# A change to a kernel

A Trainium2 kernel in Tile for eight cores. Each change is traced through the code before it is run; then its result is given, and at the end why.

## The inputs

From the reference program:

~~~python
kernel_name = 'mk_conv_seq_d1_conv_nchw512_r2_243efe'
_drawn_inputs = setup_float32
def setup_float32(seed: int=0):
    np.random.seed(seed)
    _w = jnp.asarray
    def _rec_inputs():
        import jax
        import jax.numpy as jnp
        _gk = jax.random.key(0)
        x = -9.26e-05 + 0.9999 * jax.random.normal(jax.random.fold_in(_gk, 1), (32, 256, 48, 48), jnp.float32)
        return x
    x = _rec_inputs()
    def _L0_conv_setup():
        import jax, jax.numpy as jnp
        import numpy as np
        G = 32
        EPS = 1e-05
        N_ITER = 10
        def isqrt_newton_schulz(A, num_iters):
            B, dim, _ = A.shape
            normA = jnp.linalg.norm(A.reshape(B, -1), axis=1)[:, None, None]
            Y = A / normA
            I = jnp.eye(dim, dtype=A.dtype)[None]
            Z = jnp.broadcast_to(I, A.shape)
            for _ in range(num_iters):
                T = 0.5 * (3.0 * I - Z @ Y)
                Y = Y @ T
                Z = T @ Z
            return Z / jnp.sqrt(normA)
        key = jax.random.key(0)
        kx, kw, kb = jax.random.split(key, 3)
        x = jax.random.normal(kx, (32, 256, 48, 48), dtype=jnp.float32)
        weight1 = jnp.eye(G, dtype=jnp.float32)[None] + 0.01 * jax.random.normal(kw, (1, G, G), dtype=jnp.float32)
        bias1 = 0.01 * jax.random.normal(kb, (1, G, 1), dtype=jnp.float32)
        return {'x': x, 'weight1': weight1, 'bias1': bias1}
    _L0_conv_all = _L0_conv_setup()
    _L0_conv_in = {k: v for k, v in _L0_conv_all.items() if k in ('weight1', 'bias1')}
    del _L0_conv_all
    return {'x': x, 'L0_conv_weight1': _L0_conv_in['weight1'], 'L0_conv_bias1': _L0_conv_in['bias1']}
def setup_float32(seed=0):
    import zlib
    import numpy as np
    out = dict(_drawn_inputs(seed))
    spreads = {}
    factors = {'L0_conv_bias1': 5.583}
    for name, (base, spread) in spreads.items():
        noise = np.random.default_rng([zlib.crc32(name.encode()), seed]).standard_normal(out[name].shape)
        drawn = base * np.exp(spread * noise) if base else spread * noise
        out[name] = jnp.asarray(drawn.astype(out[name].dtype))
    for name, factor in factors.items():
        out[name] = (out[name] * factor).astype(out[name].dtype)
    return out
def setup_inputs():
    return {k: jnp.asarray(v).astype(jnp.bfloat16) for k, v in setup_float32(0).items()}
~~~

## The kernel

This version passes the check below.

~~~python
import numpy as np
import concourse.bass as bass
from concourse import mybir
from concourse.libnrt import PhysicalAddress
from concourse.replica_groups import get_dma_mask_from_physical
BF = mybir.dt.bfloat16
F32 = mybir.dt.float32
ALU = mybir.AluOpType
ACT = mybir.ActivationFunctionType
ENG = mybir.EngineType
G = 32
HW = 48 * 48
NT = 18
NS = 4
M = 8 * HW
EPS = 1e-5
N_ITER = 10
XS = 34
def input_shard_spec():
    return {"x": (("core_a", "core_b", "hbm"), None, None, None)}
def _tables():
    p = np.arange(128)
    same_g = (p[:, None] % G == p[None, :] % G).astype(np.float32)
    eye32 = np.eye(128, 32, dtype=np.float32)
    parts = {
        "nfold": -same_g[:, :G] / M,
        "sel": same_g[:, :G],
        "eye": eye32,
        "neps": -EPS * eye32,
        "one": np.ones((128, 32)),
        "nine": 9.0 * eye32,
        "neg3": -3.0 * eye32,
        "fold": same_g / M,
    }
    off, cols, o = {}, [], 0
    for k, v in parts.items():
        off[k] = (o, v.shape[1])
        cols.append(v.astype(np.float32))
        o += v.shape[1]
    return np.concatenate(cols, axis=1), off
def kernel(tc, ins, outs):
    nc = tc.nc
    x, w1, b1 = ins["x"], ins["L0_conv_weight1"], ins["L0_conv_bias1"]
    out = outs[0]
    tab_np, off = _tables()
    tab_d = nc.inline_tensor(tab_np, name="tab")
    R = slice(0, 32)
    with (
        tc.sbuf_pool(name="res", bufs=1) as res,
        tc.sbuf_pool(name="wk", bufs=2) as wk,
        tc.psum_pool(name="pb", bufs=4) as pb,
        tc.psum_pool(name="pg", bufs=1) as pg,
        tc.psum_pool(name="ps", bufs=3) as ps,
    ):
        recv = res.tile([128, 28, HW], BF, name="recv")
        X = [[res.tile([128, HW], BF, name=f"x{s}_{h}") for h in range(2)] for s in range(NS)]
        tab = res.tile([128, tab_np.shape[1]], F32, name="tab_sb")
        ident = res.tile([128, 128], BF, name="ident_sb")
        w_sb = res.tile([32, 32], BF, name="w_sb")
        wt_sb = res.tile([32, 32], BF, name="wt_sb")
        u0 = res.tile([32, 32], F32, name="u0")
        u03 = res.tile([32, 32], F32, name="u03")
        b_sb = res.tile([128, 1], BF, name="b_sb")
        bias = res.tile([128, 1], F32, name="bias")
        zero = res.tile([128, 512], BF, name="zero")
        xts = [res.tile([128, 2 * NT * 4, XS], BF, name=f"xt{i}") for i in range(2)]
        def T(name, rows=slice(0, 128)):
            o, n = off[name]
            return tab[rows, o : o + n]
        def load(s, h, lo, hi, eng):
            eng.dma_start(
                out=X[s][h][:, lo:hi], in_=x[s, h * 128 : (h + 1) * 128].rearrange("p a b -> p (a b)")[:, lo:hi]
            )
        def big():
            return pb.tile([128, 512], F32, name="big")
        def warm(n):
            wm = big()
            nc.tensor.matmul(wm[0:32, 0:n], lhsT=zero[:, 0:32], rhs=zero[:, 0:n], start=True, stop=True)
        def fill(f, n=512):
            for r in range(4):
                c = (r + 1) % 4
                nc.tensor.matmul(
                    f[32 * c : 32 * c + 32, 0:n],
                    lhsT=zero[32 * r : 32 * r + 32, 0:32],
                    rhs=zero[32 * r : 32 * r + 32, 0:n],
                    start=True,
                    stop=True,
                    tile_position=(32 * r, 32 * c),
                )
        def gram(s, cuts, dve):
            xt = xts[s % 2]
            g = pg.tile([128, 33], F32, name="gram")
            n = 0
            def turn(h, a, d, b):
                o = h * NT
                nc.vector.transpose(
                    xt[:, 4 * (o + a) : 4 * (o + d), 0:32], X[s][h][:, a * 128 : d * 128].rearrange("p (b c) -> p b c", c=32)
                )
                for lo in range(d, b, 4):
                    hi = min(lo + 4, b)
                    tp = big()
                    for t in range(lo, hi):
                        for j in range(4):
                            p = t * 128 + 32 * j
                            nc.tensor.matmul(
                                tp[32 * j : 32 * j + 32, (t - lo) * 128 : (t - lo + 1) * 128],
                                lhsT=X[s][h][:, p : p + 32],
                                rhs=ident[:],
                                start=True,
                                stop=True,
                            )
                    nc.scalar.copy(
                        xt[:, 4 * (o + lo) : 4 * (o + hi), 0:32], tp[:, 0 : (hi - lo) * 128].rearrange("p (b c) -> p b c", c=32)
                    )
            def mul(h, a, d, b):
                nonlocal n
                for u in range(h * NT + a, h * NT + b):
                    for k in range(4):
                        nc.tensor.matmul(
                            g[32 * k : 32 * k + 32, :],
                            lhsT=xt[:, 4 * u + k, 0:32],
                            rhs=xt[:, 4 * u + k, 0:33],
                            start=(n == 0),
                            stop=(n == 2 * NT - 1),
                        )
                    n += 1
            pieces = [(h, a, a + d, b) for (a, b), d in zip(zip(cuts, cuts[1:]), dve) for h in range(2)]
            for i, p in enumerate(pieces):
                turn(*p)
                if s == 0 and i != 2 and i != 3:
                    warm(256 if i < 2 else 512)
                if i > 1:
                    mul(*pieces[i - 2])
            for p in pieces[-2:]:
                mul(*p)
            return g
        def cov(s, g):
            c_ps = ps.tile([32, 32], F32, name="sm")
            nc.tensor.matmul(c_ps[:], lhsT=T("eye", R), rhs=T("neps", R), start=True, stop=False)
            gs = wk.tile([128, 33], F32, name="gs")
            nc.vector.tensor_copy(gs[:], g[:])
            sc = gs[:, 32:33]
            r_ps = ps.tile([1, 32], F32, name="sm")
            nc.tensor.matmul(r_ps[:], lhsT=sc, rhs=T("sel"), start=True, stop=True)
            nc.tensor.matmul(c_ps[:], lhsT=T("nfold"), rhs=gs[:, 0:32], start=False, stop=False)
            if s == 0:
                warm(256)
                nc.vector.transpose(wt_sb[:], w_sb[:])
                nc.vector.tensor_copy(u0[:], wt_sb[:])
            rp = wk.tile([1, 32], F32, name="rp")
            nc.vector.tensor_scalar(rp[:], r_ps[:], 1.0 / M, None, ALU.mult)
            nc.tensor.matmul(c_ps[:], lhsT=rp[:], rhs=rp[:], start=False, stop=True)
            if s == 0:
                nc.vector.tensor_scalar(u03[:], u0[:], 3.0, None, ALU.mult)
            return c_ps, sc
        def mean_sum(sc):
            m_ps = ps.tile([128, 1], F32, name="sm")
            nc.tensor.matmul(m_ps[:], lhsT=T("fold"), rhs=sc, start=True, stop=True)
            return m_ps
        def chain(s, c_ps, sc):
            sq = wk.tile([32, 32], F32, name="sq")
            rs = wk.tile([32, 1], F32, name="rs")
            A = wk.tile([32, 32], F32, name="A")
            nc.vector.tensor_scalar(A[:], c_ps[:], -1.0, None, ALU.mult)
            nc.vector.scalar_tensor_tensor(sq[:], A[:], 1.0, A[:], ALU.mult, ALU.mult, accum_out=rs[:])
            F = None
            if s == 0:
                F = big()
                fill(F)
            aa = ps.tile([32, 32], F32, name="sm")
            nc.tensor.matmul(aa[:], lhsT=A[:], rhs=A[:], start=True, stop=True)
            q_ps = ps.tile([32, 1], F32, name="sm")
            nc.tensor.matmul(q_ps[:], lhsT=T("one", R), rhs=rs[:], start=True, stop=True)
            m_ps = mean_sum(sc)
            if s == 0:
                fill(F)
                fill(F)
            rq = wk.tile([32, 1], F32, name="rq")
            nc.vector.reciprocal(rq[:], q_ps[:])
            rn4 = wk.tile([32, 1], F32, name="rn4")
            nc.scalar.activation(rn4[:], rq[:], ACT.Sqrt, scale=0.0625)
            rn = wk.tile([32, 1], F32, name="rn")
            nc.scalar.activation(rn[:], rq[:], ACT.Sqrt)
            mc = wk.tile([128, 1], F32, name="mc")
            nc.scalar.mul(mc[:], m_ps[:], -1.0)
            W = wk.tile([32, 32], F32, name="W")
            nc.vector.tensor_scalar(W[:], aa[:], rq[:], None, ALU.mult)
            p2 = ps.tile([32, 32], F32, name="sm")
            nc.tensor.matmul(p2[:], lhsT=T("nine", R), rhs=A[:], start=True, stop=False)
            nc.tensor.matmul(p2[:], lhsT=A[:], rhs=W[:], start=False, stop=True)
            A2 = wk.tile([32, 32], F32, name="A2")
            nc.vector.tensor_scalar(A2[:], W[:], -1.5, None, ALU.mult)
            if s == 0:
                fill(F)
            cf = wk.tile([32, 1], F32, name="cf")
            nc.scalar.activation(cf[:], rn[:], ACT.Sqrt, scale=0.25**N_ITER)
            u_ps = ps.tile([32, 32], F32, name="sm")
            nc.tensor.matmul(u_ps[:], lhsT=A[:], rhs=u0[:], start=True, stop=True)
            P = wk.tile([32, 32], F32, name="P")
            nc.vector.scalar_tensor_tensor(P[:], p2[:], rn4[:], A2[:], ALU.mult, ALU.add)
            U = wk.tile([32, 32], F32, name="U")
            nc.vector.scalar_tensor_tensor(U[:], u_ps[:], rn[:], u03[:], ALU.mult, ALU.subtract)
            cpos = 0
            if s == 0:
                nc.gpsimd.tensor_copy(bias[:], b_sb[:])
                fill(F)
            for k in range(1, N_ITER - 1):
                last = k == N_ITER - 2
                p1 = ps.tile([32, 32], F32, name="sm")
                nc.tensor.matmul(p1[:], lhsT=P[:], rhs=P[:], start=True, stop=True)
                p2 = ps.tile([32, 32], F32, name="sm")
                nc.tensor.matmul(p2[:], lhsT=T("nine", R), rhs=P[:], start=True, stop=False)
                if s == 0:
                    fill(F)
                W = wk.tile([32, 32], F32, name="W")
                nc.vector.scalar_tensor_tensor(W[:], P[:], -6.0, p1[:], ALU.mult, ALU.add)
                u_ps = ps.tile([32, 32], F32, name="sm")
                nc.tensor.matmul(u_ps[:], lhsT=T("neg3", R), rhs=U[:], start=True, stop=False)
                nc.tensor.matmul(u_ps[:], lhsT=P[:], rhs=U[:], start=False, stop=True)
                nc.tensor.matmul(p2[:], lhsT=P[:], rhs=W[:], start=False, stop=True)
                if s == 0:
                    fill(F)
                U = wk.tile([32, 32], F32, name="U")
                if last:
                    nc.scalar.mul(U[:], u_ps[:], cf[:])
                else:
                    nc.scalar.copy(U[:], u_ps[:])
                    if s == 0 and cpos < 2 * HW:
                        h, lo = divmod(cpos, HW)
                        v = X[0][h][:, lo : lo + HW // 3]
                        nc.scalar.activation(v, v, ACT.Identity, bias=mc[:])
                        cpos += HW // 3
                Pn = wk.tile([32, 32], F32, name="P")
                nc.vector.tensor_scalar(Pn[:], p2[:], 0.25, None, ALU.mult)
                P = Pn
            return P, U, mc
        def apply(s, P, U, mc):
            f_ps = ps.tile([128, 32], F32, name="sm")
            for k in range(4):
                nc.tensor.matmul(f_ps[32 * k : 32 * k + 32, :], lhsT=T("neg3", R), rhs=U[:], start=True, stop=False)
            for k in range(4):
                nc.tensor.matmul(f_ps[32 * k : 32 * k + 32, :], lhsT=P[:], rhs=U[:], start=False, stop=True)
            W = wk.tile([128, 32], BF, name="AT")
            nc.vector.tensor_copy(W[:], f_ps[:])
            def mix(dst, src, start=True, stop=True):
                for k in range(4):
                    q = slice(32 * k, 32 * k + 32)
                    nc.tensor.matmul(dst[q], lhsT=W[q, :], rhs=src[q], start=start, stop=stop, tile_position=(32 * k, 32 * k))
            be = bias
            if s:
                mh = wk.tile([128, 2], BF, name="mh")
                nc.scalar.copy(mh[:, 0:1], mc[:])
                nc.vector.tensor_tensor(mh[:, 1:2], mc[:], mh[:, 0:1], ALU.subtract)
                b_ps = ps.tile([128, 1], F32, name="sm")
                mix(b_ps[:], mh[:, 0:1], stop=False)
                mix(b_ps[:], mh[:, 1:2], start=False)
                be = wk.tile([128, 1], F32, name="be")
                nc.vector.tensor_tensor(be[:], bias[:], b_ps[:], ALU.add)
            i = 0
            for h in range(2):
                ed = [0, 256, 512, 1024, 1536, 2048, HW] if s == 0 and h == 0 else [0, 512, 1024, 1536, 2048, HW]
                for lo, hi in zip(ed, ed[1:]):
                    y = big()
                    mix(y[:, 0 : hi - lo], X[s][h][:, lo:hi])
                    dst = X[s][h][:, lo:hi]
                    if i % 2:
                        nc.scalar.activation(dst, y[:, 0 : hi - lo], ACT.Identity, bias=be[:])
                    else:
                        nc.vector.tensor_scalar(dst, y[:, 0 : hi - lo], be[:], None, ALU.add)
                    i += 1
        cuts0, dve0 = [0, 5, 10, 14, 18], [3, 3, 3, 3]
        with tc.manual_schedule(engines={ENG.PE, ENG.DVE, ENG.Activation, ENG.Pool}):
            nc.vector.memset(zero[:], 0.0)
            nc.gpsimd.memset(ident[:], 1.0)
            nc.gpsimd.affine_select(
                out=ident[:], in_=ident[:], compare_op=ALU.is_equal, fill=0.0, base=0, pattern=[[-1, 128]], channel_multiplier=1
            )
            for xt in xts:
                nc.gpsimd.memset(xt[:, :, 32:34], 1.0)
            for a, b in zip(cuts0, cuts0[1:]):
                for h in range(2):
                    load(0, h, a * 128, b * 128, nc.sync)
            nc.scalar.preload_act_table(ACT.Sqrt)
            nc.sync.dma_start(out=tab[:], in_=tab_d[:])
            nc.sync.dma_start(out=w_sb[:], in_=w1[0])
            for k in range(4):
                nc.sync.dma_start(out=b_sb[32 * k : 32 * k + 32], in_=b1[0])
            for s in range(1, NS):
                for h in range(2):
                    load(s, h, 0, HW, nc.sync)
            for _ in range(4):
                warm(512)
            warm(256)
            for s in range(NS):
                g = gram(s, cuts0, dve0) if s == 0 else gram(s, [0, 9, 18], [5, 5])
                c_ps, sc = cov(s, g)
                P, U, mc = chain(s, c_ps, sc)
                apply(s, P, U, mc)
        groups = [list(range(8))]
        slots = [[recv[:, c * 4 + j] for j in range(4)] for c in range(7)]
        first = [(1, 0), (1, 1), (4, 0), (2, 0), (5, 0), (3, 0), (4, 1), (6, 0), (5, 1), (7, 0), (2, 1), (3, 1), (6, 1), (7, 1)]
        whole = [(r, (0, 1)) for r in (1, 4, 5, 2, 3, 6, 7)]
        turns = [
            [(r, (h,)) for r, h in first],
            whole[:1] + [(4, (0,)), (5, (0,)), (4, (1,)), (5, (1,))] + whole[3:],
            whole,
        ]
        with tc.collective(replica_groups=groups, shared_outs=[recv[:]], sems=19) as cc:
            rsem = [cc.sems[2 * c : 2 * c + 2] for c in range(7)]
            csem, half = cc.sems[14:17], {4: cc.sems[17], 5: cc.sems[18]}
            def sem_of(r, s, h):
                if s == 0:
                    return rsem[r - 1][h]
                if s == 1 and h == 1 and r in half:
                    return half[r]
                return rsem[r - 1][1 - s % 2]
            for arm in tc.SwitchCoreId([ENG.Pool, ENG.SP], n=128):
                me = arm.logical % 8
                base = arm.logical - me
                phys = lambda r: _phys(arm, base + r)
                if me == 0:
                    with tc.manual_schedule(engines={ENG.SP, ENG.Pool}):
                        for s in range(NS):
                            for h in range(2):
                                ed = ([0, 512, 1024, 1536, HW], [0, 512, 1536, HW])[h] if s == 0 else [0, HW]
                                for lo, hi in zip(ed, ed[1:]):
                                    nc.sync.dma_start(
                                        out=out[s, h * 128 : (h + 1) * 128].rearrange("p a b -> p (a b)")[:, lo:hi],
                                        in_=X[s][h][:, lo:hi],
                                    )
                            for r, hs in turns[min(s, 2)]:
                                c = r - 1
                                pa_ = phys(r)
                                n_eng = bin(get_dma_mask_from_physical(pa_.phys, arm.pa.phys)).count("1")
                                sl = [slots[c][2 * (s % 2) + h] for h in hs]
                                cc.wait_inc(sem_of(r, s, hs[0]), len(hs) * n_eng, acquire=sl)
                                for h, src in zip(hs, sl):
                                    nc.sync.dma_start(
                                        out=out[4 * r + s, h * 128 : (h + 1) * 128].rearrange("p a b -> p (a b)"), in_=src
                                    )
                                if s == 0 or s == 1 and hs[-1] == 1:
                                    mask = get_dma_mask_from_physical(arm.pa.phys, pa_.phys)
                                    cc.remote_sem_update(
                                        csem[2 if s else hs[0]], pid=pa_.pnc, routing_id=pa_.rid, dma_engine_mask=mask & -mask,
                                        release=slots[c][2:4] if s else sl,
                                    )
                else:
                    c = me - 1
                    pa_ = phys(0)
                    mask = get_dma_mask_from_physical(arm.pa.phys, pa_.phys)
                    for s in range(NS):
                        if s:
                            cc.wait_inc(csem[s - 1], 1, block_collective=True)
                        for h in range(2):
                            j = 2 * (s % 2) + h
                            cc.remote_dma(
                                slots[c][j], X[s][h][:], remote_sem=sem_of(me, s, h), pid=pa_.pnc, routing_id=pa_.rid, dma_engine_mask=mask
                            )
def _phys(arm, logical):
    from concourse.libnrt import logical_to_physical_core_id
    return PhysicalAddress.from_phys(logical_to_physical_core_id(logical, arm.node_id_4), node_id=arm.node_id_4)
~~~

## The check

Each version is built for the chip and then run in the instruction-level simulator with its race detector on. The run must end, and the outputs must be finite and agree with the reference within bounds. A version can fail by a data race, a semaphore race, a deadlock, NaN or inf, wrong values, a read of memory that it has not written, or a refusal by the build. The simulator fills memory that was never written with NaN and refuses most reads of bytes that still belong to an earlier tile. Tile gives a tile its slot at its first write; tiles of one tag take their slots in the order in which the code first writes them, while other ready work may be reordered; a deadlock over slots is found when the kernel is built.

## Change 1, to the kernel above

~~~diff
--- before.py
+++ after.py
@@ -62,6 +62,7 @@
         u03 = res.tile([32, 32], F32, name="u03")
         b_sb = res.tile([128, 1], BF, name="b_sb")
         bias = res.tile([128, 1], F32, name="bias")
+        sel = res.tile([128, 32], BF, name="sel_sb")
         zero = res.tile([128, 512], BF, name="zero")
         xts = [res.tile([128, 2 * NT * 4, XS], BF, name=f"xt{i}") for i in range(2)]
         def T(name, rows=slice(0, 128)):
@@ -127,13 +128,101 @@
             pieces = [(h, a, a + d, b) for (a, b), d in zip(zip(cuts, cuts[1:]), dve) for h in range(2)]
             for i, p in enumerate(pieces):
                 turn(*p)
-                if s == 0 and i != 2 and i != 3:
-                    warm(256 if i < 2 else 512)
                 if i > 1:
                     mul(*pieces[i - 2])
             for p in pieces[-2:]:
                 mul(*p)
             return g
+        def gram0():
+            xt = xts[0][:].rearrange("p a b -> p (a b)")[:, 0 : 2 * NT * 4 * 32]
+            xb = xt.rearrange("p (b c) -> p b c", c=32)
+            acc = ps.tile([128, 128], F32, name="sm")
+            ga = ps.tile([128, 128], F32, name="sm")
+            gb = pg.tile([128, 33], F32, name="gram")
+            n = [0, 0, 0]
+            n_late = sum(b - a for _, a, _, b in pieces0[-2:])
+            def turn(h, a, d, b):
+                o = h * NT
+                if d > a:
+                    nc.vector.transpose(
+                        xb[:, 4 * (o + a) : 4 * (o + d)], X[0][h][:, a * 128 : d * 128].rearrange("p (b c) -> p b c", c=32)
+                    )
+                for lo in range(d, b, 4):
+                    hi = min(lo + 4, b)
+                    tp = big()
+                    for t in range(lo, hi):
+                        for j in range(4):
+                            p = t * 128 + 32 * j
+                            nc.tensor.matmul(
+                                tp[32 * j : 32 * j + 32, (t - lo) * 128 : (t - lo + 1) * 128],
+                                lhsT=X[0][h][:, p : p + 32],
+                                rhs=ident[:],
+                                start=True,
+                                stop=True,
+                            )
+                    nc.scalar.copy(
+                        xb[:, 4 * (o + lo) : 4 * (o + hi)], tp[:, 0 : (hi - lo) * 128].rearrange("p (b c) -> p b c", c=32)
+                    )
+            def sums(h, a, d, b):
+                for t in range(a, b):
+                    q = n[0] % 4
+                    nc.tensor.matmul(
+                        acc[32 * q : 32 * q + 32, :],
+                        lhsT=sel[:],
+                        rhs=X[0][h][:, t * 128 : (t + 1) * 128],
+                        start=(n[0] < 4),
+                        stop=(n[0] >= 2 * NT - 4),
+                    )
+                    n[0] += 1
+            def mul(h, a, d, b):
+                for u in range(h * NT + a, h * NT + b):
+                    v = xt[:, 128 * u : 128 * u + 128]
+                    nc.tensor.matmul(ga[:], lhsT=v, rhs=v, start=(n[1] == 0), stop=(n[1] == 2 * NT - n_late - 1))
+                    n[1] += 1
+            def mul_late(h, a, d, b):
+                for u in range(h * NT + a, h * NT + b):
+                    for k in range(4):
+                        v = xb[:, 4 * u + k]
+                        nc.tensor.matmul(
+                            gb[32 * k : 32 * k + 32, 0:32], lhsT=v, rhs=v, start=(n[2] == 0), stop=(n[2] == n_late - 1)
+                        )
+                    n[2] += 1
+            late = len(pieces0) - 2
+            for i, p in enumerate(pieces0):
+                if i >= late:
+                    sums(*p)
+                turn(*p)
+                if i < late:
+                    sums(*p)
+                if i < 4:
+                    warm(256)
+                if i > 1:
+                    mul(*pieces0[i - 2])
+            junk = wk.tile([128, 128], BF, name="junk")
+            sc = wk.tile([128, 1], F32, name="sc")
+            nc.scalar.activation(junk[:], acc[:], ACT.Identity, accum_out=sc[:])
+            for p in pieces0[-2:]:
+                mul_late(*p)
+            gsa = wk.tile([128, 128], F32, name="gsa")
+            nc.scalar.copy(gsa[:], ga[:])
+            return gsa, gb, sc
+        def cov0(gsa, gb, sc):
+            c_ps = ps.tile([32, 32], F32, name="sm")
+            nc.tensor.matmul(c_ps[:], lhsT=T("eye", R), rhs=T("neps", R), start=True, stop=False)
+            r_ps = ps.tile([1, 32], F32, name="sm")
+            nc.tensor.matmul(r_ps[:], lhsT=sc[:], rhs=T("sel"), start=True, stop=True)
+            gs = wk.tile([128, 33], F32, name="gs")
+            nc.vector.tensor_copy(gs[:, 0:32], gb[:, 0:32])
+            rp = wk.tile([1, 32], F32, name="rp")
+            nc.vector.tensor_scalar(rp[:], r_ps[:], 1.0 / M, None, ALU.mult)
+            for k in range(4):
+                q = slice(32 * k, 32 * k + 32)
+                nc.tensor.matmul(c_ps[:], lhsT=T("nfold", q), rhs=gsa[q, q], start=False, stop=False, tile_position=(32 * k, 0))
+            nc.tensor.matmul(c_ps[:], lhsT=T("nfold"), rhs=gs[:, 0:32], start=False, stop=False)
+            nc.tensor.matmul(c_ps[:], lhsT=rp[:], rhs=rp[:], start=False, stop=True)
+            nc.vector.transpose(wt_sb[:], w_sb[:])
+            nc.vector.tensor_copy(u0[:], wt_sb[:])
+            return c_ps, sc[:]
         def cov(s, g):
             c_ps = ps.tile([32, 32], F32, name="sm")
             nc.tensor.matmul(c_ps[:], lhsT=T("eye", R), rhs=T("neps", R), start=True, stop=False)
@@ -143,15 +232,9 @@
             r_ps = ps.tile([1, 32], F32, name="sm")
             nc.tensor.matmul(r_ps[:], lhsT=sc, rhs=T("sel"), start=True, stop=True)
             nc.tensor.matmul(c_ps[:], lhsT=T("nfold"), rhs=gs[:, 0:32], start=False, stop=False)
-            if s == 0:
-                warm(256)
-                nc.vector.transpose(wt_sb[:], w_sb[:])
-                nc.vector.tensor_copy(u0[:], wt_sb[:])
             rp = wk.tile([1, 32], F32, name="rp")
             nc.vector.tensor_scalar(rp[:], r_ps[:], 1.0 / M, None, ALU.mult)
             nc.tensor.matmul(c_ps[:], lhsT=rp[:], rhs=rp[:], start=False, stop=True)
-            if s == 0:
-                nc.vector.tensor_scalar(u03[:], u0[:], 3.0, None, ALU.mult)
             return c_ps, sc
         def mean_sum(sc):
             m_ps = ps.tile([128, 1], F32, name="sm")
@@ -162,15 +245,17 @@
             rs = wk.tile([32, 1], F32, name="rs")
             A = wk.tile([32, 32], F32, name="A")
             nc.vector.tensor_scalar(A[:], c_ps[:], -1.0, None, ALU.mult)
-            nc.vector.scalar_tensor_tensor(sq[:], A[:], 1.0, A[:], ALU.mult, ALU.mult, accum_out=rs[:])
+            nc.scalar.activation(sq[:], c_ps[:], ACT.Square, accum_out=rs[:])
+            if s == 0:
+                nc.vector.tensor_scalar(u03[:], u0[:], 3.0, None, ALU.mult)
             F = None
             if s == 0:
                 F = big()
                 fill(F)
+            q_ps = ps.tile([32, 1], F32, name="sm")
+            nc.tensor.matmul(q_ps[:], lhsT=T("one", R), rhs=rs[:], start=True, stop=True)
             aa = ps.tile([32, 32], F32, name="sm")
             nc.tensor.matmul(aa[:], lhsT=A[:], rhs=A[:], start=True, stop=True)
-            q_ps = ps.tile([32, 1], F32, name="sm")
-            nc.tensor.matmul(q_ps[:], lhsT=T("one", R), rhs=rs[:], start=True, stop=True)
             m_ps = mean_sum(sc)
             if s == 0:
                 fill(F)
@@ -190,6 +275,8 @@
             nc.tensor.matmul(p2[:], lhsT=A[:], rhs=W[:], start=False, stop=True)
             A2 = wk.tile([32, 32], F32, name="A2")
             nc.vector.tensor_scalar(A2[:], W[:], -1.5, None, ALU.mult)
+            dep = wk.tile([32, 1], F32, name="dep")
+            nc.vector.tensor_tensor(dep[:], A2[:, 0:1], rn4[:], ALU.mult)
             if s == 0:
                 fill(F)
             cf = wk.tile([32, 1], F32, name="cf")
@@ -263,20 +350,21 @@
                     y = big()
                     mix(y[:, 0 : hi - lo], X[s][h][:, lo:hi])
                     dst = X[s][h][:, lo:hi]
-                    if i % 2:
+                    if i % 2 == 0:
                         nc.scalar.activation(dst, y[:, 0 : hi - lo], ACT.Identity, bias=be[:])
                     else:
                         nc.vector.tensor_scalar(dst, y[:, 0 : hi - lo], be[:], None, ALU.add)
                     i += 1
-        cuts0, dve0 = [0, 5, 10, 14, 18], [3, 3, 3, 3]
+        cuts0, dve0 = [0, 6, 11, 16, 18], [3, 3, 3, 3, 3, 2, 0, 2]
+        pieces0 = [(i % 2, cuts0[i // 2], cuts0[i // 2] + d, cuts0[i // 2 + 1]) for i, d in enumerate(dve0)]
         with tc.manual_schedule(engines={ENG.PE, ENG.DVE, ENG.Activation, ENG.Pool}):
             nc.vector.memset(zero[:], 0.0)
             nc.gpsimd.memset(ident[:], 1.0)
             nc.gpsimd.affine_select(
                 out=ident[:], in_=ident[:], compare_op=ALU.is_equal, fill=0.0, base=0, pattern=[[-1, 128]], channel_multiplier=1
             )
-            for xt in xts:
-                nc.gpsimd.memset(xt[:, :, 32:34], 1.0)
+            nc.gpsimd.memset(xts[1][:, :, 32:34], 1.0)
+            nc.vector.tensor_reduce(sel[:], ident[:].rearrange("p (k j) -> p j k", k=4), axis=mybir.AxisListType.X, op=ALU.max)
             for a, b in zip(cuts0, cuts0[1:]):
                 for h in range(2):
                     load(0, h, a * 128, b * 128, nc.sync)
@@ -292,8 +380,12 @@
                 warm(512)
             warm(256)
             for s in range(NS):
-                g = gram(s, cuts0, dve0) if s == 0 else gram(s, [0, 9, 18], [5, 5])
-                c_ps, sc = cov(s, g)
+                if s == 0:
+                    c_ps, sc = cov0(*gram0())
+                else:
+                    if s == 2:
+                        nc.gpsimd.memset(xts[0][:, :, 32:34], 1.0)
+                    c_ps, sc = cov(s, gram(s, [0, 9, 18], [5, 5]))
                 P, U, mc = chain(s, c_ps, sc)
                 apply(s, P, U, mc)
         groups = [list(range(8))]
~~~

### Trace

1. The diff, in its order.
- New resident `sel` [128,32] BF.
- `gram` loses its `s == 0` warm calls.
- New `gram0`: `acc` and `ga` on tag "sm" (3 banks), `gb` on tag "gram" (1 bank), `xts[0]` viewed flat with row 32, and new wk tiles `junk`, `sc`, `gsa`.
- New `cov0`: `c_ps`, `r_ps` on "sm", four matmuls with `tile_position=(32 * k, 0)`.
- `cov` loses its `s == 0` branches.
- `chain`: the square moves to ACT, `u03` moves in, `q_ps` and `aa` swap, `dep` is added.
- `apply`: ACT and DVE swap parity.
- Setup: new `cuts0`, `dve0`, `pieces0`; the ones in `xts[0]` are written at s == 2; `sel` is built by a DVE reduction.

2. `sel`. `tensor_reduce(sel[:], ident[:].rearrange("p (k j) -> p j k", k=4), ... op=ALU.max)` reads [128,32,4] and writes [128,32]. sel[p,j] is 1 where p % 32 == j. `ident` is written earlier by Pool, and Tile draws that dependency. Is a BF output a low-precision accumulation? A max of zeros and ones selects a value and adds nothing. The Trainium skill does not say what a builder checks here; nothing printed makes this a refusal.

3. Pieces. `dve0` has 8 entries, so `pieces0` = (0,0,3,6), (1,0,3,6), (0,6,9,11), (1,6,9,11), (0,11,14,16), (1,11,13,16), (0,16,16,18), (1,16,18,18). Piece 6 skips the DVE transpose and sends t=16,17 through PE and ACT. Piece 7 is all DVE; `range(18, 18, 4)` is empty. All 36 chunks are covered once.

4. Loops and start flags.
- `sums` uses q = n % 4. Trips 0..3 start quadrants 0..3; a middle trip, 17, adds into quadrant 1; trips 32..35 stop the four. A start clears only its bank × quadrant, so the other groups survive.
- `mul` runs at i=2..7 on pieces 0..5: 6+6+5+5+5+5 = 32 chunks. `n_late` = 2+2 = 4, so stop comes at n=31, the last one.
- `mul_late` takes 4 chunks × 4 quadrants, starting at n[2]=0 and stopping at 3.

5. Values. A DVE transpose and the PE route both leave 32 channels c in each block and positions over partitions, as in `gram`. `ga` sums v.T v over 128 columns; only its diagonal blocks are wanted, and `gsa[q, q]` takes those. `nfold` rows q are -I/M, so the four products plus the `gb` fold give the same negative covariance. `acc` row 32q+j holds sums of channels j mod 32, and `accum_out=sc[:]` adds its columns. `sel` and `fold` then add the four rows j. The arithmetic is right if every product is accumulated.

6. "sm" slots, in first-write order: `acc`, `ga`, `c_ps`, `r_ps`. `r_ps` needs `acc` free; `nc.scalar.activation(junk[:], acc[:], ...)` frees it and does not wait for `c_ps`. Then `q_ps` needs `ga`, freed by `nc.scalar.copy(gsa[:], ga[:])`; `aa` needs `r_ps`, freed by `rp`; `m_ps` needs `c_ps`, freed by `A` and `sq`. `p2` follows the reciprocal that frees `q_ps`, and W frees `aa`. Does ACT wait for PE work that waits for ACT? The ACT copy for piece 6 precedes the junk activation, and of ACT's work `mul_late` needs only that. No cycle. `gb` is released by the `gs` copy before s=1's gram.

7. First writes. `gs[:, 32]` is not written in `cov0`, but only `gs[:, 0:32]` is read. `xts[0]` flat columns 0..4607 are filled by the 36 chunks before their reads. At s=2 the memset of columns 32:34 precedes the copies and `rhs=xt[:, 4 * u + k, 0:33]`; at s=1 `xts[1]` was set at the start. `u0` is written in `cov0`, `u03` in `chain` before U. Closed.

8. `chain`. DVE reads `c_ps` for A while ACT reads it for `sq`. Could these reads collide in one bank? The Trainium skill's PSUM page counts read against read as a collision; Tile serializes two engines on one bank within one tensor, so the order exists. `sq` squares -A, the same value. `dep` is legal fp32 SBUF work on written inputs. The parity swap in `apply` keeps each bank with one reader.

9. The four matmuls in `cov0`:
`nc.tensor.matmul(c_ps[:], lhsT=T("nfold", q), rhs=gsa[q, q], start=False, stop=False, tile_position=(32 * k, 0))`.
Trip k=0 uses array rows 0..31, k=1 rows 32..63, k=3 rows 96..127. All four have column tile 0 and write `c_ps` partitions 0..31, 32 fp32 columns, the same bank × quadrant. Does anything order them? They are consecutive on PE with no other instruction or consumer between. Their row groups differ, so they can run concurrently in the array: the Trainium skill's TensorE page gives starts about 4 ns apart for such tiles.

10. Is queue order enough? The Trainium skill's PSUM page says writes from different row tiles of one tiling mode into one bank × quadrant collide: error at 4 or more fp32 columns, silently wrong sums at 1 or 2. Here there are 32 columns. Tile gives two TensorE instructions queue order only, and excepts exactly this case from its protection.

11. Is this pattern already in the kernel? `fill` uses `tile_position=(32 * r, 32 * c)` with c = (r+1) % 4: different row tiles, but each in its own quadrant. `mix` uses (32k, 32k), again one quadrant each. `f_ps` uses one row group with four column tiles. The older `c_ps` group had K=32 at row 0, K=128 over all rows, then K=1 at row 0; the full-height product shares row groups with its neighbours. None puts several separate row tiles into one quadrant. The new loop does, on every run, so the suspicion stands.

12. Space. Per partition the large residents are 129024 (`recv`) + 36864 (`X`) + 19584 (`xts`) + 1408 (`tab`) = 186880 bytes. The growth is about 2 KiB in `wk` and `sel`, well short of the roughly 208 KiB available. PSUM stays at 4+1+3 = 8 banks.

13. Weighing. Slots, flags, first writes and values close. The open fault is the four row tiles adding into one quadrant of `c_ps`, unordered beyond issue, which is a PSUM bank conflict. The doubt is whether the detector follows row-tile concurrency for fp32 products; if not, the sums come out right and the version passes. The forecast is a conflict on `c_ps`.

Verdict before the run: it fails with a data race (chance of passing: 36 in 100).

### Result

The version failed with a data race.

~~~text
concourse.bass_interp.WorkerRaceCondition: Worker process crashed during simulation: 1 (exit code 1), 2 (exit code 1), 3 (exit code 1), 4 (exit code 1), 5 (exit code 1), 6 (exit code 1), 7 (exit code 1), 8 (exit code 1)
Worker 1 raised bass_rust.PsumBankConflict: PSUM bank conflict (core 0): PE WRITE(sm_357) and the earlier PE WRITE(sm_357) both use PSUM bank 6, partitions 0-31, and nothing orders them: the earlier instruction is PE instruction #325 and engine PE is only synchronized with PE instructions through #290. PSUM collision: two Tensor Engine matmuls from different row tiles (stationary operands at SBUF partitions 0 and 32, tiling mode 32x32) write the same PSUM bank quadrant (partitions 0-31 and 0-31) without ordering. The PE array runs different row tiles of one tiling mode concurrently; on trn2 th [cut]
Prior Instruction I-365 :  PE Matmult wait:S[Activation_88]>=9 out=[dt.float32@sm_357_set:[[32, 32], [1, 32]]] in=[dt.float32@gsa_355_set:[[128, 32], [1, 32]], dt.float32@tab_sb_118_set:[[352, 32], [1, 32]]] start_tensor_calc=False stop_tensor_calc=False tile_size=(32, 32) tile_position=(0, 0)  layer=timed_kernel
Current Instruction I-366 :  PE Matmult out=[dt.float32@sm_357_set:[[32, 32], [1, 32]]] in=[dt.float32@gsa_355_set+4128:[[128, 32], [1, 32]], dt.float32@tab_sb_118_set+11264:[[352, 32], [1, 32]]] start_tensor_calc=False stop_tensor_calc=False tile_size=(32, 32) tile_position=(32, 0)  layer=timed_kernel
Prior Instruction Traceback:
File "kernel.py", line 384, in kernel
c_ps, sc = cov0(*gram0())
File "kernel.py", line 220, in cov0
nc.tensor.matmul(c_ps[:], lhsT=T("nfold", q), rhs=gsa[q, q], start=False, stop=False, tile_position=(32 * k, 0))
~~~

## Trying a fix

Steps 9 to 11 found it: I-365 at tile_position (0, 0) and I-366 at (32, 0), the k=0 and k=1 products of `cov0`, both write `sm_357`, bank 6, partitions 0-31. The cut message suffices. One full-height product over packed diagonal blocks removes the separate row tiles.

~~~diff
--- before.py
+++ after.py
@@ -204,6 +204,8 @@
             for p in pieces0[-2:]:
                 mul_late(*p)
-            gsa = wk.tile([128, 128], F32, name="gsa")
-            nc.scalar.copy(gsa[:], ga[:])
+            gsa = wk.tile([128, 32], F32, name="gsa")
+            for k in range(4):
+                q = slice(32 * k, 32 * k + 32)
+                nc.scalar.copy(gsa[q, :], ga[q, q])
             return gsa, gb, sc
         def cov0(gsa, gb, sc):
@@ -216,7 +218,5 @@
             rp = wk.tile([1, 32], F32, name="rp")
             nc.vector.tensor_scalar(rp[:], r_ps[:], 1.0 / M, None, ALU.mult)
-            for k in range(4):
-                q = slice(32 * k, 32 * k + 32)
-                nc.tensor.matmul(c_ps[:], lhsT=T("nfold", q), rhs=gsa[q, q], start=False, stop=False, tile_position=(32 * k, 0))
+            nc.tensor.matmul(c_ps[:], lhsT=T("nfold"), rhs=gsa[:], start=False, stop=False)
             nc.tensor.matmul(c_ps[:], lhsT=T("nfold"), rhs=gs[:, 0:32], start=False, stop=False)
             nc.tensor.matmul(c_ps[:], lhsT=rp[:], rhs=rp[:], start=False, stop=True)
~~~

Four ACT copies keep each diagonal block on its own partitions, and one K=128 product sums them through `nfold`, as the following `gs` product already does. The `ga` slot is freed after the fourth copy, before `q_ps` needs it; `gsa` shrinks from 512 to 128 bytes per partition. The remaining risk is a fault later in `chain` or `apply`, which the first run never reached; the trace of those parts closes, so a pass is likely. Chance of passing: 87 in 100.

The patched version passed the check.

The run confirms that the patched version builds, ends and gives right values in the simulator; it was not run on a chip. The patch cures the fault: the separate row tiles are gone, and no ordering was added. It gives up the single ACT copy of `ga`, now four smaller copies, and the four PE products, now one. The rest of change 1 stays. The printed code shows no other place to mend.

## Why change 1 failed

The rule that decides the case is on the PSUM page of the Trainium skill: different row tiles of one tiling mode may not write one bank quadrant without ordering. Before the change a single product over all 128 partitions protected this fold. A chip would be harmed: the skill reports error 1004 for such writes at 4 or more fp32 columns, and here there are 32.

The trace in hindsight. The forecast was right. Step 9 found the pair and step 10 decided it with the row-tile exception. Step 11 correctly separated `fill` and `mix`, whose tiles land in different quadrants. Step 6's reuse of `acc`'s slot by `r_ps` also holds, and the patched version passed with the same three "sm" slots. The first result settles step 13's doubt: the detector follows row tiles for fp32 products.

To carry over. When a change splits a matmul into products over 32-partition operand slices, check that no two of them with different row tiles write the same PSUM bank quadrant, since queue order on TensorE does not separate them.
